# A change to a kernel

A Trainium2 kernel in raw Bass. Each change is traced through the code before it is run; then its result is given, and at the end why.

## The inputs

From the reference program:

~~~python
kernel_name = 'mk_macaron_d1_jaxref_r8_9120e1'
_drawn_inputs = setup_inputs
def setup_inputs(seed: int=0):
    np.random.seed(seed)
    _w = jnp.asarray
    def _L0_attn_setup():
        import jax, jax.numpy as jnp
        import numpy as np
        import math
        NUM_HEADS = 16
        ROPE_BASE = 10000.0
        def _rope_cos_sin(seq_len, head_dim, dtype):
            half = head_dim // 2
            inv_freq = 1.0 / ROPE_BASE ** (jnp.arange(0, head_dim, 2, dtype=jnp.float32) / head_dim)
            t = jnp.arange(seq_len, dtype=jnp.float32)
            freqs = jnp.einsum('i,j->ij', t, inv_freq)
            cos = jnp.cos(freqs).astype(dtype)[None, None]
            sin = jnp.sin(freqs).astype(dtype)[None, None]
            return (cos, sin)
        def _apply_rope(x, cos, sin):
            half = x.shape[-1] // 2
            x1, x2 = (x[..., :half], x[..., half:])
            return jnp.concatenate([x1 * cos - x2 * sin, x2 * cos + x1 * sin], axis=-1)
        key = jax.random.key(seed)
        ks = jax.random.split(key, 5)
        B, S, H = (2, 256, 256)
        scale = 1.0 / math.sqrt(H)
        return {'hidden_states': jax.random.normal(ks[0], (B, S, H), dtype=jnp.float32), 'Wq': jax.random.normal(ks[1], (H, H), dtype=jnp.float32) * scale, 'Wk': jax.random.normal(ks[2], (H, H), dtype=jnp.float32) * scale, 'Wv': jax.random.normal(ks[3], (H, H), dtype=jnp.float32) * scale, 'Wo': jax.random.normal(ks[4], (H, H), dtype=jnp.float32) * scale}
    _L0_attn_in = _L0_attn_setup()
    def _L0_ffn_setup():
        import jax, jax.numpy as jnp
        import numpy as np
        B, S, D = (2, 128, 256)
        E, F, TOP_K = (8, 176, 2)
        key = jax.random.key(seed)
        k1, k2, k3, k4, k5 = jax.random.split(key, 5)
        scale = 0.02
        return {'hidden_states': jax.random.normal(k1, (B, S, D), jnp.float32), 'gate_w': jax.random.normal(k2, (E, D), jnp.float32) * scale, 'w_gate': jax.random.normal(k3, (E, D, F), jnp.float32) * scale, 'w_up': jax.random.normal(k4, (E, D, F), jnp.float32) * scale, 'w_down': jax.random.normal(k5, (E, F, D), jnp.float32) * scale}
    _L0_ffn_in = _L0_ffn_setup()
    _d = {'L0_attn_hidden_states': _L0_attn_in['hidden_states'], 'L0_attn_Wq': _L0_attn_in['Wq'], 'L0_attn_Wk': _L0_attn_in['Wk'], 'L0_attn_Wv': _L0_attn_in['Wv'], 'L0_attn_Wo': _L0_attn_in['Wo'], 'L0_ffn_gate_w': _L0_ffn_in['gate_w'], 'L0_ffn_w_gate': _L0_ffn_in['w_gate'], 'L0_ffn_w_up': _L0_ffn_in['w_up'], 'L0_ffn_w_down': _L0_ffn_in['w_down']}
    _x0 = _d['L0_attn_hidden_states']
    _d['L0_attn_hidden_states'] = jax.random.normal(jax.random.fold_in(jax.random.key(seed), 1), (4, 1024, 256), dtype=_x0.dtype)
    del _x0
    return _d
def setup_inputs(seed=0):
    import zlib
    import numpy as np
    out = dict(_drawn_inputs(seed))
    spreads = {}
    factors = {'L0_ffn_gate_w': 6.682,
     'L0_ffn_w_gate': 5.861,
     'L0_ffn_w_up': 5.803,
     'L0_ffn_w_down': 5.792}
    for name, (base, spread) in spreads.items():
        noise = np.random.default_rng([zlib.crc32(name.encode()), seed]).standard_normal(out[name].shape)
        drawn = base * np.exp(spread * noise) if base else spread * noise
        out[name] = jnp.asarray(drawn.astype(out[name].dtype))
    for name, factor in factors.items():
        out[name] = (out[name] * factor).astype(out[name].dtype)
    return out
~~~

## The kernel

This version passes the check below. Parts that the changes do not touch are left out, as marked.

~~~python
from contextlib import ExitStack
import numpy as np
import concourse.bass as bass
from concourse import mybir
from concourse.alu_op_type import AluOpType as ALU
F32 = mybir.dt.float32
F32R = mybir.dt.float32r
BF16 = mybir.dt.bfloat16
I32 = mybir.dt.int32
U32 = mybir.dt.uint32
ACT = mybir.ActivationFunctionType
AX = mybir.AxisListType
P = 128
B, S, D = 4, 1024, 256
T = B * S
NT = T // P
TB = S // P
KD = D // P
E, F, TOPK = 8, 176, 2
FH = F // 2
SLOT_TILES = TOPK * NT + E - 1
LOT = 16
DEEP = 8
EPS = 1e-5
NH, HD = 16, 16
HG = 4
# ... lines 27 to 35 stand in the diff
CONST_N = sum(w for _, w in CONST_WIDTHS)
def constants():
    c = np.zeros((P, CONST_N), np.float32)
    def put(name, value):
        at, w = CONST_AT[name]
        c[:, at:at + w] = np.broadcast_to(np.asarray(value, np.float32).reshape(-1, w), (P, w))
    p = np.arange(P)
    put("ident", np.eye(P))
    put("before", (p[:, None] < p[None, :]))
    mask = np.zeros((P, 512), np.float32)
    mask[:, 384:] = np.where(p[None, :] <= p[:, None], 0.0, NEG)
    put("mask", mask)
    inv_freq = (np.float32(1.0) / np.float32(10000.0) ** (np.arange(0, HD, 2, dtype=np.float32) / np.float32(HD))).astype(np.float32)
    pos = (np.arange(NT)[None, :] % TB * P + p[:, None]).astype(np.float32)
    angle = (pos[:, :, None] * inv_freq).astype(np.float32)
    cos, sin = np.cos(angle), np.sin(angle)
    put("cos", np.concatenate([cos, cos], axis=2).reshape(P, -1))
    put("sin", np.concatenate([-sin, sin], axis=2).reshape(P, -1))
# ... lines 54 to 59 stand in the diff
    def __init__(self, eng, sem):
        self.eng, self.sem, self.n = eng, sem, 0
    def inc(self, ins):
        ins.then_inc(self.sem, 1)
        self.n = self.n + 1
    def wait(self):
        self.eng.wait_ge(self.sem, self.n)
    def then_wait(self, ins):
        self.inc(ins)
        self.wait()
class Moments:
    def __init__(self, dve, sem, stats, mv, x_sb, variance, mean):
        self.dve, self.sem, self.stats, self.mv, self.x_sb, self.variance, self.mean = dve, sem, stats, mv, x_sb, variance, mean
    def tile(self, t, u):
        self.dve.bn_stats(self.stats[:, u, :], self.x_sb[:, t, :]).then_inc(self.sem, 1)
    def four(self, i, var_ready):
        dve = self.dve
        dve.wait_ge(self.sem, 8 * i + 4)
        at = 4 * (i % 2)
        for u in range(4):
            dve.bn_aggr(self.mv[:, at + u, :], self.stats[:, at + u, :]).then_inc(self.sem, 1)
        dve.wait_ge(self.sem, 8 * i + 8)
        dve.tensor_scalar(self.variance[:, 4 * i:4 * i + 4], self.mv[:, at:at + 4, 1], EPS, None, ALU.add)
        dve.tensor_scalar(self.mean[:, 4 * i:4 * i + 4], self.mv[:, at:at + 4, 0], -1.0, None, ALU.mult).then_inc(var_ready, 1)
    def eight(self, i):
        dve = self.dve
        dve.wait_ge(self.sem, 16 * i + 8)
        for u in range(8):
            dve.bn_aggr(self.mv[:, u, :], self.stats[:, u, :]).then_inc(self.sem, 1)
        dve.wait_ge(self.sem, 16 * i + 16)
        dve.tensor_scalar(self.variance[:, bass.ds(8 * i, 8)], self.mv[:, :, 1], EPS, None, ALU.add)
        dve.tensor_scalar(self.mean[:, bass.ds(8 * i, 8)], self.mv[:, :, 0], -1.0, None, ALU.mult)
def norm_factors(pool, own, minus_half, rstd, nmr, moments):
    own.then_wait(pool.memset(minus_half[:], -0.5))
    for i in range(NT // 8):
        eight = slice(8 * i, 8 * i + 8)
        own.then_wait(pool.tensor_tensor(rstd[:, eight], rstd[:, eight], minus_half[:], ALU.pow))
        pool.tensor_tensor(nmr[:, eight], nmr[:, eight], rstd[:, eight], ALU.mult).then_inc(moments, 1)
# ... lines 98 to 108 left out
def ffn_phase(nc, tag, cst, x_sb, rstd, nmr, w_mix, gate_sb, w_gate, w_up, w_down, xn_dram, y_dram, spare, out):
    ctx = ExitStack()
    with Semaphores(nc) as sems, ctx:
# ... lines 112 to 115 left out
        def sem(name):
            return sems.new(f"{tag}_{name}")
        carved = [0]
        def carve(rows, *shape):
            n = int(np.prod(shape))
            at, carved[0] = carved[0], carved[0] + n
            assert carved[0] <= T // P * D
# ... lines 123 to 126 left out
        dn_hi = sb("dn_hi", [FH, E, 2, D], F32R)
        dn_lo = sb("dn_lo", [FH, E, 2, D], F32R)
        gu_raw = carve(P, 2, KD, 2 * F)
        dn_raw = carve(FH, 2, 2, D)
# ... lines 131 to 137 left out
        best = sb("best", [P, TOPK, NT])
        is_best = sb("is_best", [P, NT, E])
        others = sb("others", [P, NT, E])
        chosen = sb("chosen", [P, TOPK, NT])
# ... lines 142 to 144 left out
        hot = sb("hot", [P, TOPK, E, NT])
# ... lines 146 to 150 left out
        work = sb("work", [P, SLOT_TILES * E])
# ... lines 152 to 155 left out
        EIGHTS = SLOT_TILES // 8 + 2
# ... lines 157 to 159 left out
        slot_f = sb("slot_f", [P, TOPK * NT])
        slot_i = sb("slot_i", [P, TOPK * NT], I32)
        slot_ji = sb("slot_ji", [P, TOPK * NT], I32)
        slot_pi = sb("slot_pi", [P, TOPK * NT], I32)
        slot_j = sb("slot_j", [P, TOPK * NT], BF16)
        slot_p = sb("slot_p", [P, TOPK * NT], BF16)
        count_lot = sb("count_lot", [P, P, LOT], BF16)
        tile256 = sb("tile256", [P, TOPK * NT], BF16)
        at_tile = sb("at_tile", [P, 2, 2 * SLOT_TILES, LOT], BF16)
# ... lines 169 to 172 left out
        empty = sb("empty", [P, SLOT_TILES])
        low = sb("low", [P, SLOT_TILES])
        pair_i = sb("pair_i", [P, SLOT_TILES], I32)
        token_i = sb("token_i", [P, SLOT_TILES], I32)
        xg_at = carved[0]
        xg = carve(P, DEEP, D)
        xT_hi = sb("xT_hi", [P, 2, KD, P], F32R)
        xT_lo = sb("xT_lo", [P, 2, KD, P], F32R)
        sg = sb("sg", [P, 2, F])
        h = sb("h", [P, 2, F])
        hT_hi = sb("hT_hi", [FH, 2, 2, P], F32R)
        hT_lo = sb("hT_lo", [FH, 2, 2, P], F32R)
        carved[0] = 0
        y_sb = carve(P, DEEP, D)
        carved[0] = xg_at
        xn = carve(P, 8, D)
        carved[0] = 0
        yb = carve(P, 8, TOPK, D)
        ps_xT = [pb(f"ps_xT{i}", [P, KD, P]) for i in range(2)]
        ps_gu = [pb(f"ps_gu{i}", [P, 4 * P]) for i in range(2)]
        ps_hT_bank = [pb(f"ps_hT{i}", [P, 2, P]) for i in range(2)]
        ps_hT = [bank[0:FH, :, :] for bank in ps_hT_bank]
        ps_y = [pb(f"ps_y{i}", [P, D]) for i in range(2)]
        ps_turn = [bank[:, :, :] for bank in ps_xT + ps_hT_bank]
        ps_lgT = [bank[0:E, :] for bank in ps_gu]
        ps_lg = ps_y[0][:, 0:NT * E].rearrange("p (t e) -> p t e", e=E)
        ps_before = ps_gu[1][:, 0:E * NT].rearrange("p (e t) -> p e t", e=E)
        ps_total = ps_gu[0][:, 0:E * NT].rearrange("p (e t) -> p e t", e=E)
        ps_owner = ps_y[1][:, 0:2 * SLOT_TILES]
        gu_in = [sem(f"gu_in{i}") for i in range(2)]
        dn_in = [sem(f"dn_in{i}") for i in range(2)]
        w_parts, w_own = sem("w_parts"), sem("w_own")
        stats_own, moments = sem("stats_own"), sem("moments")
        lgT_ready, lg_ready, count_ready = sem("lgT_ready"), sem("lg_ready"), sem("count_ready")
        xn_ready, xn_turned, xnT_ready, logits_done = sem("xn_ready"), sem("xn_turned"), sem("xnT_ready"), sem("logits_done")
        xn_stored = [sem(f"xn_stored{i}") for i in range(8)]
        dve_own, gap_ready, egap_ready = sem("dve_own"), sem("gap_ready"), sem("egap_ready")
        hot_ready, ranks_ready = sem("hot_ready"), sem("ranks_ready")
        one_hot_ready, one_hot_used, owner_ready = sem("one_hot_ready"), sem("one_hot_used"), sem("owner_ready")
        slots_ready, experts_ready, pool_init = sem("slots_ready"), sem("experts_ready"), sem("pool_init")
        gathered = [sem(f"gathered{i}") for i in range(DEEP)]
        scattered = [sem(f"scattered{i}") for i in range(DEEP)]
        xT_ready, xhi_ready, xlo_ready = sem("xT_ready"), sem("xhi_ready"), sem("xlo_ready")
        gu_ready, sg_ready, h_ready = sem("gu_ready"), sem("sg_ready"), sem("h_ready")
        hT_ready, hhi_ready, hlo_ready = sem("hT_ready"), sem("hhi_ready"), sem("hlo_ready")
        y_ready, y_out = sem("y_ready"), sem("y_out")
        y_in = [sem(f"y_in{i}") for i in range(8)]
        mixed, mix_own = sem("mixed"), sem("mix_own")
        out_stored = sem("out_stored")
        block = ctx.enter_context(nc.Block())
        def gu_src(w, e):
            return w[e, :, :].rearrange("(k p) f -> p k f", p=P)
        def expert_steps(eng, step):
            for j in range(SLOT_TILES + 2):
                step(j, j % 4)
        def is_tile(j):
            return not isinstance(j, int) or 0 <= j < SLOT_TILES
        def is_token_tile(t):
            return not isinstance(t, int) or 0 <= t < NT
        @block.sync
        def _(sp):
            def load_weights(e):
                if e >= 2:
                    sp.wait_ge(w_parts, 2 * (e - 1))
                sp.dma_start(gu_raw[:, e % 2, :, 0:F], gu_src(w_gate, e)).then_inc(gu_in[e % 2], 16)
                sp.dma_start(gu_raw[:, e % 2, :, F:2 * F], gu_src(w_up, e)).then_inc(gu_in[e % 2], 16)
                sp.dma_start(dn_raw[:, e % 2, :, :], w_down[e, :, :].rearrange("(c p) d -> p c d", p=FH)).then_inc(dn_in[e % 2], 16)
            load_weights(0)
            load_weights(1)
# ... lines 242 to 247 stand in the diff
                sp.wait_ge(scattered[q], 16 * len(range(q, SLOT_TILES, DEEP)))
            if out is not None:
                for t in range(NT):
                    sp.wait_ge(mixed, t - 7 + 8)
                    sp.dma_start(yb[:, t % 8, :, :].rearrange("p c d -> p (c d)"),
                                 y_dram[t * P * TOPK:(t + 1) * P * TOPK, :].rearrange("(p c) d -> p (c d)", c=TOPK)
                                 ).then_inc(y_in[t % 8], 16)
                for q in range(4):
                    sp.wait_ge(mixed, 8 + 8 * (q + 1))
                    sp.dma_start(out[q * 8 * P:(q + 1) * 8 * P, :].rearrange("(t p) d -> p t d", p=P),
                                 x_sb[:, 8 * q:8 * q + 8, :]).then_inc(out_stored, 16)
                sp.wait_ge(out_stored, 64)
        @block.gpsimd
        def _(pool):
            own = Own(pool, w_own)
            norm_factors(pool, own, minus_half, rstd, nmr, moments)
            for e in range(E):
                pool.wait_ge(gu_in[e % 2], 32 * (e // 2 + 1))
                own.then_wait(pool.tensor_copy(gu_hi[:, e, :, :], gu_raw[:, e % 2, :, :]))
                pool.tensor_tensor(gu_lo[:, e, :, :], gu_raw[:, e % 2, :, :], gu_hi[:, e, :, :].bitcast(F32),
                                   ALU.subtract).then_inc(w_parts, 1)
                pool.wait_ge(dn_in[e % 2], 16 * (e // 2 + 1))
                own.then_wait(pool.tensor_copy(dn_hi[:, e, :, :], dn_raw[:, e % 2, :, :]))
# ... lines 271 to 289 stand in the diff
                    gather((j + DEEP + 1) % DEEP, token)
                if pair is not None:
                    scatter(j - 2, (j - 2) % DEEP, pair)
            def fixed_step(j):
                step(j, j % 4, token_i[:, j + DEEP + 1:j + DEEP + 2] if is_tile(j + DEEP + 1) else None, pair_i[:, j - 2:j - 1] if is_tile(j - 2) else None)
            for j in range(-DEEP - 1, SLOT_TILES + 2):
                fixed_step(j)
        @block.vector
        def _(dve):
            dve.sem_inc(mixed, 8)
            own = Own(dve, dve_own)
            def copy_turned(t):
                i, u = t // 4, t % 4
                dve.wait_ge(xn_turned, t + 1)
                if u == 0:
                    wait(dve, logits_done, i - 1)
                dve.tensor_copy(xnT[:, i % 2, :, u * P:(u + 1) * P], ps_turn[u]).then_inc(xnT_ready, 1)
            def copy_logits(i):
                dve.wait_ge(logits_done, i + 1)
                wait(dve, lg_ready, i - 1)
                dve.tensor_copy(lgT[:, i % 2, :], ps_lgT[i % 2]).then_inc(lgT_ready, 1)
            for i in range(NT // 4 + 1):
                for u in range(4):
                    if i < NT // 4:
                        copy_turned(4 * i + u)
                    if u == 1 and i > 0:
                        copy_logits(i - 1)
            own.inc(dve.tensor_copy(before_bf[:], cst("before")))
            own.then_wait(dve.memset(ones_bf[:], 1.0))
            by_tile = [P, NT, E]
            below = cst("below").unsqueeze(1).to_broadcast(by_tile)
            def over_experts(x):
                return x.unsqueeze(2).to_broadcast(by_tile)
            def choose(c, logits):
                own.then_wait(dve.tensor_reduce(best[:, c, :], logits, AX.X, ALU.max))
                own.then_wait(dve.tensor_tensor(is_best[:], logits, over_experts(best[:, c, :]), ALU.is_equal))
                own.then_wait(dve.tensor_tensor(is_best[:], is_best[:], below, ALU.mult))
                own.then_wait(dve.tensor_reduce(chosen[:, c, :], is_best[:], AX.X, ALU.min))
                own.then_wait(dve.tensor_tensor(hot[:, c, :, :].rearrange("p e t -> p t e"), below, over_experts(chosen[:, c, :]), ALU.is_equal))
            dve.wait_ge(lg_ready, NT // 4)
            choose(0, ps_lg)
            own.then_wait(dve.scalar_tensor_tensor(others[:], hot[:, 0, :, :].rearrange("p e t -> p t e"), NEG, ps_lg, ALU.mult, ALU.add))
# ... lines 332 to 335 left out
            own.then_wait(dve.tensor_scalar(den[:], egap[:], 1.0, None, ALU.add))
            own.then_wait(dve.reciprocal(gap[:], den[:]))
            own.inc(dve.tensor_scalar(w_mix[:, 0, :], gap[:], 0.5, None, ALU.mult))
            own.inc(dve.scalar_tensor_tensor(w_mix[:, 1, :], egap[:], 0.5, gap[:], ALU.mult, ALU.mult))
            dve.wait_ge(ranks_ready, 1)
            ones_t = ones_bf[:, 0:NT]
            for e in range(E):
                own.inc(dve.tensor_tensor_scan(running[:, e, :], ones_t, ps_total[:, e, :], 0.0, ALU.mult, ALU.add))
            own.wait()
            own.inc(dve.tensor_scalar(n_pairs[:], running[:, :, NT - 1], float(P - 1), None, ALU.add))
            own.then_wait(dve.tensor_tensor(base[:], running[:], ps_total, ALU.subtract))
            own.inc(dve.tensor_scalar(n_pairs[:], n_pairs[:], 7, None, ALU.logical_shift_right))
            own.then_wait(dve.tensor_tensor(base[:], ps_before, base[:], ALU.add))
            own.then_wait(dve.tensor_copy(n_tiles[:], n_pairs[:]))
            own.then_wait(dve.tensor_tensor_scan(last_tile[:], ones_bf[:, 0:E], n_tiles[:], 0.0, ALU.mult, ALU.add))
            own.then_wait(dve.tensor_tensor(first_tile[:], last_tile[:], n_tiles[:], ALU.subtract))
            own.then_wait(dve.scalar_tensor_tensor(base[:], first_tile[:].unsqueeze(2).to_broadcast([P, E, NT]), float(P), base[:],
                                                   ALU.mult, ALU.add))
            own.then_wait(dve.tensor_tensor(hot[:].rearrange("p c e t -> p c (e t)"), hot[:].rearrange("p c e t -> p c (e t)"),
                                            base[:].rearrange("p e t -> p (e t)").unsqueeze(1).to_broadcast([P, TOPK, E * NT]), ALU.mult))
            own.then_wait(dve.tensor_reduce(slot_f[:].rearrange("p (c t) -> p c t", c=TOPK), hot[:].rearrange("p c e t -> p c t e"), AX.X, ALU.add))
            own.then_wait(dve.tensor_copy(slot_i[:], slot_f[:]))
            own.inc(dve.tensor_scalar(slot_ji[:], slot_i[:], 7, None, ALU.logical_shift_right))
            own.then_wait(dve.tensor_scalar(slot_pi[:], slot_i[:], P - 1, None, ALU.bitwise_and))
            own.inc(dve.tensor_copy(slot_j[:], slot_ji[:]))
            own.then_wait(dve.tensor_copy(slot_p[:], slot_pi[:]))
            dve.wait_ge(count_ready, 2)
            for lot in range(TOPK * NT // LOT):
                b, of = lot % 2, slice(LOT * lot, LOT * (lot + 1))
                hit, by_tile_no = at_tile[:, b, SLOT_TILES:2 * SLOT_TILES, :], at_tile[:, b, 0:SLOT_TILES, :]
                per_tile = [P, SLOT_TILES, LOT]
                wait(dve, one_hot_used, lot - 1)
                own.then_wait(dve.tensor_tensor(hit, count_lot[:, 0:SLOT_TILES, :], slot_j[:, of].unsqueeze(1).to_broadcast(per_tile), ALU.is_equal))
                own.then_wait(dve.tensor_tensor(by_tile_no, hit, tile256[:, of].unsqueeze(1).to_broadcast(per_tile), ALU.mult))
                dve.tensor_scalar(hit, hit, cst("low")[:, LOT * lot // NT:LOT * lot // NT + 1], None, ALU.mult).then_inc(one_hot_ready, 1)
                dve.tensor_tensor(at_row[:, b, :, :], count_lot[:], slot_p[:, of].unsqueeze(1).to_broadcast([P, P, LOT]),
# ... lines 372 to 378 stand in the diff
            tiles = cst("count")[:, 0:SLOT_TILES]
            begun_j = work[:].rearrange("p (j e) -> p j e", e=E)
            own.then_wait(dve.tensor_tensor(begun_j, tiles.unsqueeze(2).to_broadcast([P, SLOT_TILES, E]),
                                            first_tile[:].unsqueeze(1).to_broadcast([P, SLOT_TILES, E]), ALU.is_ge))
            own.then_wait(dve.memset(expert_f[:], 1.0))
            flat = expert_f[:].rearrange("p i k -> p (i k)")
            own.then_wait(dve.tensor_reduce(flat[:, 2:2 + SLOT_TILES], begun_j, AX.X, ALU.add))
            own.then_wait(dve.tensor_scalar(flat, flat, -1.0, None, ALU.add))
            number = expert_f[:, :, 7]
            for k in range(6, -1, -1):
                own.then_wait(dve.scalar_tensor_tensor(packed_f[:, k % 2, :], number, 8.0, expert_f[:, :, k], ALU.mult, ALU.add))
                number = packed_f[:, k % 2, :]
            dve.tensor_copy(packed[:], number).then_inc(experts_ready, 1)
            def x_low(j, b):
                dve.wait_ge(xhi_ready, j + 1)
                wait(dve, gu_ready, j - 1)
                dve.tensor_tensor(xT_lo[:, b, :, :], ps_xT[b][:], xT_hi[:, b, :, :].bitcast(F32), ALU.subtract).then_inc(xlo_ready, 1)
            def h_product(j, b):
                dve.wait_ge(sg_ready, j + 1)
                wait(dve, hT_ready, j - 1)
                dve.tensor_tensor(h[:, b, :], ps_gu[b][:, F:2 * F], sg[:, b, :], ALU.mult).then_inc(h_ready, 1)
            def h_low(j, b):
                dve.wait_ge(hhi_ready, j + 1)
                wait(dve, y_ready, j - 1)
                dve.tensor_tensor(hT_lo[:, b, :, :], ps_hT[b], hT_hi[:, b, :, :].bitcast(F32), ALU.subtract).then_inc(hlo_ready, 1)
            def steps(j, u):
                b = u % 2
                if is_tile(j):
                    h_product(j, b)
                if is_tile(j - 1):
                    h_low(j - 1, 1 - b)
                if is_tile(j + 2):
                    x_low(j + 2, b)
            x_low(0, 0)
            x_low(1, 1)
            expert_steps(dve, steps)
            def mix(t, u, c):
                dve.scalar_tensor_tensor(x_sb[:, t, :], yb[:, u, c, :], w_mix[:, c, bass.ds(t, 1)], x_sb[:, t, :],
                                         ALU.mult, ALU.add).then_inc(mixed if c else mix_own, 1)
            def mix_step(t, u):
                dve.wait_ge(y_in[u], 2 * (t - u) + 16)
                mix(t, u, 0)
                if t > 0:
                    dve.wait_ge(mix_own, t)
                    mix(t - 1, (u - 1) % 8, 1)
            if out is not None:
                for t in range(NT):
                    mix_step(t, t % 8)
                dve.wait_ge(mix_own, NT)
                mix(NT - 1, 7, 1)
        @block.scalar
        def _(act):
# ... lines 431 to 437 stand in the diff
                normalise(t, t % 8)
            act.activation(count_lot[:], cst("count").unsqueeze(2).to_broadcast([P, P, LOT]), ACT.Copy).then_inc(count_ready, 1)
            act.activation(tile256[:], cst("tile256"), ACT.Copy).then_inc(count_ready, 1)
            act.wait_ge(gap_ready, 1)
            act.activation(egap[:], gap[:], ACT.Exp).then_inc(egap_ready, 1)
            def x_high(j, b):
                act.wait_ge(xT_ready, j + 1)
                wait(act, gu_ready, j - 1)
                act.activation(xT_hi[:, b, :, :], ps_xT[b][:], ACT.Copy).then_inc(xhi_ready, 1)
            def y_copy(j, u):
                act.wait_ge(y_ready, j + 1)
                wait(act, scattered[u], 16 * (j // DEEP))
                act.activation(y_sb[:, u, :], ps_y[u % 2][:], ACT.Copy).then_inc(y_out, 1)
            def silu(j, b):
                act.wait_ge(gu_ready, j + 1)
                wait(act, h_ready, j - 1)
                act.activation(sg[:, b, :], ps_gu[b][:, 0:F], ACT.Silu).then_inc(sg_ready, 1)
            def h_high(j, b):
                act.wait_ge(hT_ready, j + 1)
                wait(act, y_ready, j - 1)
                act.activation(hT_hi[:, b, :, :], ps_hT[b], ACT.Copy).then_inc(hhi_ready, 1)
            def steps(j, u):
                b = u % 2
                if is_tile(j):
                    silu(j, b)
                if is_tile(j - 1):
                    h_high(j - 1, 1 - b)
                if is_tile(j + 2):
                    x_high(j + 2, b)
                if is_tile(j - 2):
                    y_copy(j - 2, (j - 2) % DEEP)
            x_high(0, 0)
# ... lines 470 to 472 left out
        def _(pe):
            ident = cst("ident")
            def turn(t):
                pe.wait_ge(xn_ready, t + 1)
                wait(pe, xnT_ready, t - 3)
                for k in range(KD):
                    mm = pe.transpose(ps_turn[t % 4][:, k, :], xn[:, t % 8, k * P:(k + 1) * P], ident)
# ... lines 480 to 502 left out
            for i in range(TOPK * NT):
                lot, b = i // LOT, i // LOT % 2
                pe.wait_ge(one_hot_ready, 2 * lot + 2)
                mm = pe.matmul(ps_owner, at_row[:, b, :, i % LOT], at_tile[:, b, :, i % LOT], start=(i == 0), stop=(i == TOPK * NT - 1))
                if i % LOT == LOT - 1:
                    mm.then_inc(one_hot_used if i < TOPK * NT - 1 else owner_ready, 1)
            pe.wait_ge(experts_ready, 1)
            pe.wait_ge(w_parts, 2 * E)
            def turn_x(j, u):
                b = u % 2
                pe.wait_ge(gathered[u], 16 * (j // DEEP + 1))
                wait(pe, xlo_ready, j - 1)
                for k in range(KD):
                    mm = pe.transpose(ps_xT[b][:, k, :], xg[:, u, k * P:(k + 1) * P], ident)
                mm.then_inc(xT_ready, 1)
            def gate_up(j, e, b):
# ... lines 519 to 521 left out
                for k in range(KD):
                    for x_part, w_part in ((xT_hi, gu_hi), (xT_hi, gu_lo), (xT_lo, gu_hi)):
                        n += 1
                        mm = pe.matmul(ps_gu[b][:, 0:2 * F], x_part[:, b, k, :], w_part[:, bass.ds(e, 1), k, :].rearrange("p a f -> p (a f)"),
# ... lines 526 to 533 left out
            def down(j, e, b):
# ... lines 535 to 537 left out
                for c in range(2):
                    for h_part, w_part in ((hT_hi, dn_hi), (hT_hi, dn_lo), (hT_lo, dn_hi)):
                        n += 1
                        mm = pe.matmul(ps_y[b][:], h_part[:, b, c, :], w_part[:, bass.ds(e, 1), c, :].rearrange("p a f -> p (a f)"),
                                       start=(n == 1), stop=(n == 6))
                mm.then_inc(y_ready, 1)
            def experts(i):
                _, values = nc.values_load_multi_w_load_instructions(packed[0:1, bass.ds(i, 2)], engines=[mybir.EngineType.PE],
# ... lines 546 to 563 left out
            for i in range(SLOT_TILES // 8):
                eight(i)
            eight(SLOT_TILES // 8, SLOT_TILES % 8 + 2)
def known(n, *values):
    return isinstance(n, int) and n in values
def wait(eng, semaphore, value):
    if not isinstance(value, int) or value > 0:
        eng.wait_ge(semaphore, value)
# ... lines 572 to 576 left out
UNITS2 = [(half, j, max(HALF * half, P * j), HALF * (half + 1) - max(HALF * half, P * j), pair)
          for half in range(2) for j in range(4 * half + 4) for pair in range(2)]
# ... lines 579 to 621 left out
class Stacks:
# ... lines 623 to 641 left out
    def load(self, sp, g, b, which=range(6)):
        issue = 0
        for qk, stack in ((0, self.q[b]), (1, self.k[b])):
            parts = self.qk_dram.rearrange("z b c (f r) s -> z (b c f) r s", f=2)[:, bass.ds((g // NG) * 2 * NG + g % NG + qk * NG, 1), :, :]
# ... lines 646 to 652 left out
def projection_phase(nc, cst, x_sb, rstd, nmr, w_mix, y_dram, v_sb, qkv_hi, qkv_lo, qk_dram, stacks):
    ctx = ExitStack()
    with Semaphores(nc) as sems, ctx:
# ... lines 656 to 659 left out
        def sem(name):
            return sems.new(f"p_{name}")
        QK = 2 * D
        minus_half = sb("minus_half", [P, 4])
        yb = sb("yb", [P, YB, TOPK, D])
        stats, mv = sb("stats", [P, 8, 6]), sb("mv", [P, 8, 2])
        xn = sb("xn", [P, 2, D])
# ... lines 667 to 675 left out
        ps_v = [pb(f"ps_v{i}", [P, D]) for i in range(2)]
# ... lines 677 to 694 left out
        def _(sp):
            def load_y(t):
                wait(sp, mixed, t - YB + 1)
                sp.dma_start(yb[:, t % YB, :, :].rearrange("p c d -> p (c d)"),
                             y_dram[t * P * TOPK:(t + 1) * P * TOPK, :].rearrange("(p c) d -> p (c d)", c=TOPK)).then_inc(y_in[t % YB], 16)
            def store(pair):
                b, u = pair // (TB // 2), pair % (TB // 2)
                sp.wait_ge(rlo_ready, 2 * pair + 2)
                for part, rT in enumerate((rT_hi, rT_mid, rT_lo)):
                    to = qk_dram[part, b, :, :, 2 * P * u:2 * P * (u + 1)]
                    sp.dma_start(to.rearrange("c r s -> r c s"), rT[:, pair % RTS, :, :]).then_inc(stored[pair % RTS], 16)
# ... lines 706 to 723 left out
        def _(pool):
            own = Own(pool, pool_own)
            own.then_wait(pool.memset(minus_half[:], -0.5))
# ... lines 727 to 729 left out
            def norm_factors_of(i):
                four = slice(4 * i, 4 * i + 4)
                pool.wait_ge(var_ready, i + 1)
                own.then_wait(pool.tensor_tensor(rstd[:, four], rstd[:, four], minus_half[:], ALU.pow))
                pool.tensor_tensor(nmr[:, four], nmr[:, four], rstd[:, four], ALU.mult).then_inc(moments, 1)
# ... lines 735 to 754 left out
        def _(dve):
# ... lines 756 to 759 left out
            def turn_angles(t, b):
# ... lines 761 to 763 left out
                cos = cst("cos").rearrange("p (t d) -> p t d", d=HD)[:, bass.ds(t, 1), :].to_broadcast(halves)
                sin = cst("sin").rearrange("p (t d) -> p t d", d=HD)[:, bass.ds(t, 1), :].to_broadcast(halves)
                x = ps_qk[b][:].rearrange("p (h d) -> p h d", d=HD)
                dve.tensor_tensor(by_cos[:, b, :].rearrange("p (h d) -> p h d", d=HD), x, cos, ALU.mult)
                y = by_sin[:, b, :].rearrange("p (h d) -> p h d", d=HD)
                dve.tensor_tensor(y[:, :, 0:HD // 2], x[:, :, HD // 2:HD], sin[:, :, 0:HD // 2], ALU.mult)
                dve.tensor_tensor(y[:, :, HD // 2:HD], x[:, :, 0:HD // 2], sin[:, :, HD // 2:HD], ALU.mult).then_inc(angled, 1)
# ... lines 771 to 776 left out
            def mix_second(t):
                dve.wait_ge(begun, t + 1)
                dve.scalar_tensor_tensor(x_sb[:, t, :], yb[:, t % YB, 1, :], w_mix[:, 1, t:t + 1], x_sb[:, t, :],
                                         ALU.mult, ALU.add).then_inc(mixed, 1)
# ... lines 781 to 798 left out
        def _(act):
# ... lines 800 to 803 left out
            def normalise(t, b):
                act.wait_ge(moments, t // 4 + 1)
                wait(act, xT_ready, t - 1)
                act.activation(xn[:, b, :], x_sb[:, t, :], ACT.Identity, bias=nmr[:, bass.ds(t, 1)], scale=rstd[:, bass.ds(t, 1)]).then_inc(xn_ready, 1)
# ... lines 808 to 811 left out
            def v_copy(t, b):
                act.wait_ge(qkv_ready, t + 1)
                act.activation(v_sb[:, bass.ds(t // TB, 1), :, bass.ds(t % TB, 1), :].rearrange("p b g t d -> p (b t) g d"),
# ... lines 815 to 839 left out
        def _(pe):
            ident = cst("ident")
            def turn_x(t, b):
                pe.wait_ge(xn_ready, t + 1)
                wait(pe, xlo_ready, t - 1)
                for k in range(KD):
                    mm = pe.transpose(ps_xT[b][:, k, :], xn[:, b, k * P:(k + 1) * P], ident)
                mm.then_inc(xT_ready, 1)
            def project(t, b):
# ... lines 849 to 852 left out
                for k in range(KD):
                    for x_part, w_part in ((xT_hi, qkv_hi), (xT_hi, qkv_lo), (xT_lo, qkv_hi)):
                        n += 1
                        pe.matmul(ps_qk[b][:], x_part[:, b, k, :], w_part[:, k, 0:QK], start=(n == 1), stop=(n == 3 * KD))
                        mm = pe.matmul(ps_v[b][:], x_part[:, b, k, :], w_part[:, k, QK:QK + D], start=(n == 1), stop=(n == 3 * KD))
# ... lines 858 to 873 left out
def attention_phase(nc, cst, v_sb, stacks):
    ctx = ExitStack()
    with Semaphores(nc) as sems, ctx:
# ... lines 877 to 880 left out
        def sem(name):
            return sems.new(f"a_{name}")
# ... lines 883 to 923 left out
        def passed_in(g):
# ... lines 925 to 927 left out
            for x in PASSED:
                steps.append([])
                for kind, ahead, r in x:
                    if exists(g + ahead):
                        steps[-1].append((kind, ahead, r, number + k, (bank + k) % 3))
# ... lines 933 to 951 left out
        def _(pool):
            def copy_v(g, b):
                wait(pool, pv_done, NV * (g - 1))
                pool.tensor_copy(v_st[b % 2][:, :, :, 0:HD],
                                 v_sb[:].rearrange("p b g t d -> p (b g) t d")[:, bass.ds(g, 1), :, :]
                                 .rearrange("p o t (h d) -> p (o t) h d", d=HD)).then_inc(v_copied, 1)
            copy_v(0, 0)
            zero = pool.to_reg(0.0)
# ... lines 960 to 969 left out
        def _(dve):
            def read_unit(b, r, n, bank):
# ... lines 972 to 977 left out
                if k0 + nk == P * (i + 1):
                    dve.tensor_tensor_reduce(unused[:, bank, 0:nk], ps, cst("mask")[:, HALF - nk:HALF], 1.0, NEG, ALU.add, ALU.max, at).then_inc(taken, 1)
# ... lines 980 to 985 left out
            def rows_of_max(g, n, bank):
                dve.wait_ge(passed, n + 1)
                turned = ps_m[bank][0:HG * TB, 0:P]
                dve.tensor_scalar(max_row[:, 0, :], turned, -1.0, None, ALU.mult).then_inc(max_high, 1)
                dve.wait_ge(max_high, g + 1)
                dve.scalar_tensor_tensor(max_row[:, 1, :], turned, -1.0, max_row[:, 0, :], ALU.mult, ALU.subtract).then_inc(taken, 1)
                dve.wait_ge(taken, n + 1)
                dve.sem_inc(max_row_ready, 1)
            def divide(g, half, n, bank):
# ... lines 995 to 999 left out
                to = v_sb[:].rearrange("p b g t d -> p (b g) t d")[:, bass.ds(g, 1), 4 * half:4 * half + 4, :]
                to = to.rearrange("p o t (h d) -> p (o t) h d", d=HD)
                dve.tensor_tensor(to, sums[:, :, :, 0:HD], recip[:, half, :, :].unsqueeze(3).to_broadcast([P, 4, HG, HD]), ALU.mult).then_inc(taken, 1)
# ... lines 1003 to 1010 left out
            def group(g, b):
                for step in passed_in(g):
                    for kind, ahead, r, n, bank in step:
                        if kind == "scores":
                            read_unit((b + ahead) % RING, r, n, bank)
                        elif kind == "sums":
# ... lines 1017 to 1022 left out
        def _(act):
# ... lines 1024 to 1027 left out
            def group(g, b):
                for s, (half, j, q0, nq, pair) in enumerate(UNITS2):
# ... lines 1030 to 1040 left out
        def _(pe):
            ident = cst("ident")
# ... lines 1043 to 1054 left out
            def second_unit(g, b, s):
                half, j, q0, nq, pair = UNITS2[s]
                if not (is_first(g) and s < 2):
                    pe.wait_ge(exp_done, N2 * g + s - 1)
                for n in range(2):
                    h = 2 * pair + n
# ... lines 1061 to 1090 left out
            def group(g, b):
                def pass_on(step):
                    for kind, ahead, r, n, bank in step:
                        to = (b + ahead) % RING
                        if kind == "scores":
# ... lines 1096 to 1098 left out
                        elif kind == "sums":
# ... lines 1100 to 1121 left out
def output_phase(nc, cst, x_sb, variance, mean, v_sb, wo_hi, wo_lo, out):
    ctx = ExitStack()
    with Semaphores(nc) as sems, ctx:
# ... lines 1125 to 1128 left out
        def sem(name):
            return sems.new(f"o_{name}")
        cx = sb("cx", [P, 4, D])
# ... lines 1132 to 1137 left out
        ps_o = [pb(f"ps_o{i}", [P, D]) for i in range(2)]
# ... lines 1139 to 1159 left out
        def _(pe):
            def turn(t, b):
                pe.wait_ge(cx_ready, t + 1)
                wait(pe, clo_ready, t - 3)
                for k in range(KD):
                    mm = pe.transpose(ps_cT[b][:, k, :], cx[:, b, k * P:(k + 1) * P], cst("ident"))
# ... lines 1166 to 1185 left out
        def _(act):
            def fetch(t, b):
                wait(act, cT_ready, t - 3)
                act.activation(cx[:, b, :].rearrange("p (a g d) -> p a g d", a=1, g=NG),
                               v_sb[:, bass.ds(t // TB, 1), :, bass.ds(t % TB, 1), :].rearrange("p b g t d -> p (b t) g d"),
# ... lines 1191 to 1204 left out
        def _(dve):
            def low(t, u):
# ... lines 1207 to 1213 left out
            def step(i, u):
                t = 8 * i + u
                if is_tile(t):
                    low(t, u % 4)
# ... lines 1218 to 1231 left out
def setup_phase(nc, consts, x, gate_w, wq, wk, wv, wo, const_sb, x_sb, gate_sb, qkv_hi, qkv_lo, wo_hi, wo_lo, variance, mean):
    ctx = ExitStack()
    with ctx:
        raw = ctx.enter_context(nc.sbuf_tensor("s_raw", [P, 4, 2, D], F32))
        gate_raw = ctx.enter_context(nc.sbuf_tensor("s_gate_raw", [E, D], F32))
# ... lines 1237 to 1248 left out
        def cst(name):
            at, w = CONST_AT[name]
            return const_sb[:, at:at + w]
        def parts(m):
            if m == 3:
                return wo_hi[:], wo_lo[:]
            return qkv_hi[:, :, m * D:(m + 1) * D], qkv_lo[:, :, m * D:(m + 1) * D]
# ... lines 1256 to 1272 left out
        def _(pe):
            pe.wait_ge(consts_in, 16)
            pe.wait_ge(w_in[4], 16)
            for k in range(KD):
                mm = pe.transpose(ps_gate[:, k, :], gate_raw[:, k * P:(k + 1) * P], cst("ident")[0:E, 0:E])
            mm.then_inc(turned, 1)
            for m in range(4):
                pe.wait_ge(w_in[m], 16)
                for k in range(KD):
                    for c in range(2):
                        mm = pe.transpose(ps[m][:, k, c, :], raw[:, m, c, k * P:(k + 1) * P], cst("ident"))
                mm.then_inc(turned, 1)
        @block.vector
        def _(dve):
            moments_of = Moments(dve, stats_own, stats, mv, x_sb, variance, mean)
            for q in range(4):
                dve.wait_ge(x_in[q], 16)
                for u in range(8):
                    moments_of.tile(8 * q + u, u)
                moments_of.eight(q)
            dve.wait_ge(turned, 1)
            dve.tensor_copy(gate_sb[:], ps_gate[:])
            for m in range(4):
                dve.wait_ge(hi_done, m + 1)
                hi, lo = parts(m)
                dve.tensor_tensor(lo.rearrange("p k (c o) -> p k c o", c=2), ps[m][:],
                                  hi.bitcast(F32).rearrange("p k (c o) -> p k c o", c=2), ALU.subtract).then_inc(lo_done, 1)
def program(nc, consts, x, gate_w, w_gate, w_up, w_down, wq, wk, wv, wo, out, phases=("ffn1", "attn", "ffn2")):
    ctx = ExitStack()
    with ctx:
        def sb(name, shape, dt=F32):
            return ctx.enter_context(nc.sbuf_tensor(name, shape, dt))
        x = x.rearrange("b s d -> (b s) d")
        out = out.rearrange("b s d -> (b s) d")
        const_sb = sb("const_sb", [P, CONST_N])
# ... lines 1308 to 1315 stand in the diff
            return const_sb[:, at:at + w]
        v_sb = sb("v_sb", [P, B, NG, TB, HG * HD])
        spare = v_sb[:].rearrange("p b g t d -> p (b g t d)")
        x_sb = sb("x_sb", [P, NT, D])
        rstd, nmr = sb("rstd", [P, NT]), sb("nmr", [P, NT])
        w_mix = sb("w_mix", [P, TOPK, NT])
        setup_phase(nc, consts, x, gate_w, wq, wk, wv, wo, const_sb, x_sb, gate_sb, qkv_hi, qkv_lo, wo_hi, wo_lo, rstd, nmr)
        last = phases[-1]
        if "ffn1" in phases:
            ffn_phase(nc, "f1", cst, x_sb, rstd, nmr, w_mix, gate_sb, w_gate, w_up, w_down, xn_dram, y_dram, spare, out if last == "ffn1" else None)
        if "attn" in phases:
            with Semaphores(nc) as sems, ExitStack() as stacks_ctx:
                stacks = Stacks(stacks_ctx, nc, sems, qk_dram)
                projection_phase(nc, cst, x_sb, rstd, nmr, w_mix, y_dram, v_sb, qkv_hi, qkv_lo, qk_dram, stacks)
                attention_phase(nc, cst, v_sb, stacks)
            output_phase(nc, cst, x_sb, rstd, nmr, v_sb, wo_hi, wo_lo, out if last == "attn" else None)
        if "ffn2" in phases:
            ffn_phase(nc, "f2", cst, x_sb, rstd, nmr, w_mix, gate_sb, w_gate, w_up, w_down, xn_dram, y_dram, spare, out)
INPUTS = ["L0_attn_hidden_states", "L0_ffn_gate_w", "L0_ffn_w_gate", "L0_ffn_w_up", "L0_ffn_w_down",
          "L0_attn_Wq", "L0_attn_Wk", "L0_attn_Wv", "L0_attn_Wo"]
def kernel(**inputs):
    import concourse.bacc as bacc
    from concourse.bass_utils import run_bass_kernel_spmd
    nc = bacc.Bacc("TRN2", target_bir_lowering=False, num_devices=1)
    arrays = {"consts": constants()}
    arrays.update({name: np.ascontiguousarray(inputs[name]) for name in INPUTS})
    args = [nc.dram_tensor(name, a.shape, mybir.dt.from_np(a.dtype), kind="ExternalInput").ap() for name, a in arrays.items()]
    out = nc.dram_tensor("out", (B, S, D), F32, kind="ExternalOutput").ap()
    program(nc, *args, out)
    return run_bass_kernel_spmd(nc, [arrays], core_ids=[0]).results[0]["out"]
~~~

## The check

Each version is built for the chip and then run in the instruction-level simulator with its race detector on. The run must end, and the outputs must be finite and agree with the reference within bounds. A version can fail by a data race, a semaphore race, a deadlock, NaN or inf, wrong values, a read of memory that it has not written, or a refusal by the build. The simulator fills memory that was never written with NaN and refuses most reads of bytes that still belong to an earlier tile.

## Change 1, to the kernel above

~~~diff
--- before.py
+++ after.py
@@ -27,9 +27,8 @@
 NG = NH // HG
 HALF = 512
 NEG = -3.0e38
-EMPTY = 1.0e6
 CONST_WIDTHS = [("ident", 128), ("before", 128), ("mask", 512), ("cos", NT * HD), ("sin", NT * HD),
-                ("below", E), ("count", 128), ("tile256", TOPK * NT), ("low", TOPK)]
+                ("below", E), ("count", 128), ("tile256", TOPK * NT), ("low", TOPK), ("past", 1)]
 CONST_AT = {}
 for _name, _w in CONST_WIDTHS:
     CONST_AT[_name] = (sum(w for _, w in CONST_WIDTHS[:len(CONST_AT)]), _w)
@@ -54,6 +53,7 @@
     put("below", np.arange(E) - E)
     put("count", np.arange(128))
     put("tile256", np.tile(TOPK * P * np.arange(NT), TOPK))
+    put("past", TOPK * T + 1 + p[:, None])
     put("low", TOPK * p[:, None] + np.arange(TOPK)[None, :] + 1)
     return c
 class Own:
@@ -242,6 +242,8 @@
             for t in range(NT):
                 sp.wait_ge(xn_ready, t + 1)
                 sp.dma_start(xn_dram[t * P:(t + 1) * P, :], xn[:, t % 8, :]).then_inc(xn_stored[t % 8], 16)
+                if t == 0:
+                    sp.dma_start(xn_dram[T:T + P // TOPK, :], xn[0:P // TOPK, 0, :]).then_inc(xn_stored[0], 16)
                 if t % 5 == 4 and t // 5 + 2 < E:
                     load_weights(t // 5 + 2)
             for q in range(DEEP):
@@ -271,19 +273,16 @@
                 pool.tensor_tensor(dn_lo[:, e, :, :], dn_raw[:, e % 2, :, :], dn_hi[:, e, :, :].bitcast(F32),
                                    ALU.subtract).then_inc(w_parts, 1)
             for u in range(8):
-                pool.wait_ge(xn_stored[u], 16 * (NT // 8))
+                pool.wait_ge(xn_stored[u], 16 * (NT // 8 + (u == 0)))
             pool.wait_ge(xn_turned, NT)
             pool.memset(xg, 0.0).then_inc(pool_init, 1)
             pool.wait_ge(pool_init, 1)
             pool.wait_ge(slots_ready, 1)
-            last_token, last_pair = pool.to_reg(T - 1), pool.to_reg(TOPK * T - 1)
             def gather(slot, token):
-                pool.indirect_dma_start(xg[:, slot, :], None, xn_dram, bass.IndirectOffsetOnAxis(ap=token, axis=0),
-                                        bounds_check=last_token, oob_is_err=False).then_inc(gathered[slot], 16)
+                pool.indirect_dma_start(xg[:, slot, :], None, xn_dram, bass.IndirectOffsetOnAxis(ap=token, axis=0)).then_inc(gathered[slot], 16)
             def scatter(j, slot, pair):
                 pool.wait_ge(y_out, j + 1)
-                pool.indirect_dma_start(y_dram, bass.IndirectOffsetOnAxis(ap=pair, axis=0), y_sb[:, slot, :], None,
-                                        bounds_check=last_pair, oob_is_err=False).then_inc(scattered[slot], 16)
+                pool.indirect_dma_start(y_dram, bass.IndirectOffsetOnAxis(ap=pair, axis=0), y_sb[:, slot, :], None).then_inc(scattered[slot], 16)
             def step(j, u, token, pair):
                 if token is not None:
                     wait(pool, xT_ready, j + 2)
@@ -372,7 +371,7 @@
                                   ALU.is_equal).then_inc(one_hot_ready, 1)
             dve.wait_ge(owner_ready, 1)
             in_tile = ps_owner[:, SLOT_TILES:2 * SLOT_TILES]
-            own.then_wait(dve.tensor_scalar(empty[:], in_tile, 0.0, EMPTY, ALU.is_equal, ALU.mult))
+            own.then_wait(dve.tensor_scalar(empty[:], in_tile, 0.0, cst("past"), ALU.is_equal, ALU.mult))
             own.then_wait(dve.scalar_tensor_tensor(low[:], in_tile, -1.0, empty[:], ALU.add, ALU.add))
             own.then_wait(dve.tensor_tensor(pair_i[:], ps_owner[:, 0:SLOT_TILES], low[:], ALU.add))
             dve.tensor_scalar(token_i[:], pair_i[:], 1, None, ALU.logical_shift_right).then_inc(slots_ready, 1)
@@ -431,7 +430,7 @@
             def normalise(t, u):
                 if u == 0:
                     act.wait_ge(moments, t // 8 + 1)
-                wait(act, xn_stored[u], 16 * (t // 8))
+                wait(act, xn_stored[u], 16 * (t // 8 + (u == 0)) if t >= 8 else 0)
                 wait(act, xn_turned, t - 7)
                 act.activation(xn[:, u, :], x_sb[:, t, :], ACT.Identity, bias=nmr[:, t:t + 1], scale=rstd[:, t:t + 1]).then_inc(xn_ready, 1)
             for t in range(NT):
@@ -1308,8 +1307,8 @@
         gate_sb = sb("gate_sb", [P, KD, E])
         qkv_hi, qkv_lo = (sb(f"qkv_{p}", [P, KD, 3 * D], F32R) for p in ("hi", "lo"))
         wo_hi, wo_lo = (sb(f"wo_{p}", [P, KD, D], F32R) for p in ("hi", "lo"))
-        xn_dram = nc.dram_tensor("xn_dram", [T, D], F32, kind="Internal").ap()
-        y_dram = nc.dram_tensor("y_dram", [T * TOPK, D], F32, kind="Internal").ap()
+        xn_dram = nc.dram_tensor("xn_dram", [T + P // TOPK, D], F32, kind="Internal").ap()
+        y_dram = nc.dram_tensor("y_dram", [T * TOPK + P, D], F32, kind="Internal").ap()
         qk_dram = nc.dram_tensor("qk_dram", [3, B, 2 * KD, P, S], BF16, kind="Internal").ap()
         def cst(name):
             at, w = CONST_AT[name]
~~~

### Trace

1. The diff, hunk by hunk.
 - Constants: `EMPTY` goes, and `("past", 1)` joins at the end of `CONST_WIDTHS`.
 - `constants()`: `put("past", TOPK * T + 1 + p[:, None])`.
 - SP: after the store of tile 0, a second store of `xn[0:64, 0, :]` to `xn_dram[4096:4160]`, adding 16 to `xn_stored[0]`.
 - Pool: the wait on `xn_stored[0]` becomes 16 * 5. Gather and scatter lose `bounds_check`, and `last_token` and `last_pair` go.
 - DVE: `empty` is multiplied by `cst("past")` instead of `EMPTY`.
 - ACT: the wait on `xn_stored[u]` in `normalise` gets an extra 16 for u = 0.
 - DRAM: `xn_dram` has 4160 rows and `y_dram` has 8320.

2. Is `past` written and shaped before its read? `p[:, None]` is [128, 1], reshaped to (-1, 1) and broadcast to [128, 1]. The slot is last, so no earlier offset moves, and `const_sb` is sized by `CONST_N`, which includes it. `const_sb` grows by 4 bytes per partition. The load line is left out. The pattern is the one used for `low`, loaded in the setup phase. No remaining printed line names `EMPTY`.

3. Is the new scalar legal on VectorE? `tensor_scalar(empty[:], in_tile, 0.0, cst("past"), is_equal, mult)` has one PSUM tensor input, one immediate and one fp32 [P, 1] pointer operand in SBUF. The Trainium skill's VectorE page allows a [P, 1] operand read per partition and says that pointer scalars do not count as tensor inputs. All start at partition 0. It closes.

4. What indices result? For an empty slot, `in_tile` is 0, so `empty` = 8193 + p, `low` = -1 + 8193 + p = 8192 + p, and the by-tile part is 0. `pair_i` = 8192 + p, running 8192 to 8319, and `token_i` = 4096 + p // 2, running 4096 to 4159. For an owned slot, `empty` is 0 and `low` = `in_tile` - 1, as before. All values are exact in fp32. The largest indices equal the last rows of the enlarged tensors, so dropping the bounds check leaves no access outside.

5. Are rows 4096..4159 of `xn_dram` written before a gather reads them? The SP store fills all 64 rows from normalised tile 0, after `sp.wait_ge(xn_ready, 1)`. Pool waits `xn_stored[0]` >= 80: tiles 0, 8, 16 and 24 give 64 and the pad store gives 16, the total ever posted. The pad store has therefore landed, and its read of `xn`, whose bytes `xg` shares, is finished before the memset of `xg`. Closed.

6. Can the two stores on one semaphore satisfy a wait early? At t = 8 ACT waits 16 * (1 + 1) = 32, the full total from tile 0 and the pad store. At t = 16 it waits 48, at t = 24 it waits 64. Tile 8's store follows `xn_ready` 9, hence `normalise(8)`, hence the 32, so no later increment can stand in. At t = 0 the guard gives 0, and `wait` is skipped. For u = 1 to 7 the values are as before. Closed.

7. Within one scatter, are destination rows distinct? Row 8192 + p differs per partition, and owned pairs are unique. The DMA page's warning about repeated indices in one DMA is met.

8. Across scatters: do two tiles with empty slots write the same pad row? `SLOT_TILES` = 64 + 7 = 71 tiles give 9088 slots for 8192 pairs, so 896 slots are empty in total. They previously carried about 1e6 and were skipped by `bounds_check=last_pair, oob_is_err=False`. Now each writes row 8192 + p for its partition p. An expert's last tile is empty at its tail partitions, so partition 127 is empty in nearly every such tile. Tiles after the last used one are empty on all 128 partitions: if 8 partial tiles leave about 64 empty each, that is 512, and the other 384 make 3 wholly empty tiles, say 68, 69 and 70. Each writes all of `y_dram[8192:8320]`.

9. What orders the scatters of tiles 68, 69 and 70? `scatter` waits only `y_out` >= j + 1. `y_copy(j)` waits `scattered[u]` at 16 * (j // DEEP), where `scatter` gets u = (j - 2) % DEEP of its step, so tile j's copy follows the scatter of tile j - 8. For j = 69, slot 5, the wait is 16 * 8, covering tiles 5, 13, ..., 61. Nothing there concerns tile 68. The semaphores `scattered[4]`, `scattered[5]` and `scattered[6]` are separate, and SP waits for them only at the end. The printed part of `step` holds no wait on `scattered`.

10. Does the Pool queue order them? All three scatters are issued from Pool. The Trainium skill's page on DMA states that two DMAs through the same engine are not ordered, that a later one may complete before an earlier write, and that the completion semaphore is the only ordering. Scatter 69 is issued without waiting for scatter 68, and both write the same 128 DRAM rows. That is an unordered write against a write.

11. Could the routing avoid the overlap? It would need 71 used tiles and every pair of partial tiles with a common empty partition at least 8 apart. An expert with fewer than about 900 pairs already places two last tiles closer than 8. With random routing of 4096 tokens over 8 experts, some overlap is close to certain, in `f1` and again in `f2`.

12. Does the overlap harm values? No later load touches rows from 8192: `y_dram[t * P * TOPK:(t + 1) * P * TOPK]` ends at 8192 for t = 31. The contents are finite, from tile 0's rows. The output would be right whichever write lands last. Only the race detector can object, and only if it resolves indirect rows. The passing code also had up to 8 scatters in flight, with disjoint rows, so a detector taking the whole tensor without exempting one queue would have refused it already.

13. Weighing. Indices, semaphore totals, initialised rows and operand legality all close. The one open fault is unordered writes by nearby scatters to the shared pad rows of `y_dram`, which the old bounds check suppressed. A data race is the likeliest first failure. A detector that does not follow indirect destinations, or that treats one DMA queue as ordered, would let the version pass with correct values.

Verdict before the run: it fails with a data race (chance of passing: 42 in 100).

### Result

The version failed with a data race.

~~~text
RaceCondition: Single-core race (core 0)
WRITE(y_dram) without proper synchronization with prior op WRITE(y_dram) that updates f1_scattered1 to 144, but this WRITE only waited on f1_scattered1 >= 128. Both are SDMA packets (numbered per (queue, engine) ring, over the whole run, in the order their producers registered them): prior is packet #136 on SWDGE queue 0 (qPoolDynamic) engine 8; current is packet #137 on SWDGE queue 0 (qPoolDynamic) engine 8: same ring (engine 8), but no packet from #136 up to (not including) #137 carries DMB or WB, and a bit on the later packet itself orders nothing before it. Remedy: DMB or WB on the earlier [cut]
Prior Instruction I-946 :  PL DMACopy out=[dt.float32@y_dram_set:[[256, 8320], [1, 256]]] in=[dt.float32@v_sb_set+256:[[8192, 128], [1, 256]], dt.int32@f1_pair_i_set+65:[[71, 128], [1, 1]], R[Pool_last_index_944]] queue=qPoolDynamic mode=Copy oob_is_err=True cce_op=AluOpType.bypass single_packet=False ant_dge_precooked=False  update:S[f1_scattered1]+=16
Current Instruction I-950 :  PL DMACopy out=[dt.float32@y_dram_set:[[256, 8320], [1, 256]]] in=[dt.float32@v_sb_set+512:[[8192, 128], [1, 256]], dt.int32@f1_pair_i_set+66:[[71, 128], [1, 1]], R[Pool_last_index_948]] queue=qPoolDynamic mode=Copy oob_is_err=True cce_op=AluOpType.bypass single_packet=False ant_dge_precooked=False  update:S[f1_scattered2]+=16
~~~

## Trying a fix

Step 10 found this fault. I-946 scatters tile 65 (`pair_i+65`), raising `f1_scattered1` to 144 = 16 * 9; I-950 scatters tile 66 after only 128, tile 57's total. They are packets 136 and 137; the remedy is cut. Each tile needs its own pad rows.

~~~diff
--- before.py
+++ after.py
@@ -372,8 +372,10 @@
             dve.wait_ge(owner_ready, 1)
             in_tile = ps_owner[:, SLOT_TILES:2 * SLOT_TILES]
-            own.then_wait(dve.tensor_scalar(empty[:], in_tile, 0.0, cst("past"), ALU.is_equal, ALU.mult))
+            own.then_wait(dve.tensor_scalar(low[:], cst("count")[:, 0:SLOT_TILES], float(P), cst("past"), ALU.mult, ALU.add))
+            own.then_wait(dve.scalar_tensor_tensor(empty[:], in_tile, 0.0, low[:], ALU.is_equal, ALU.mult))
             own.then_wait(dve.scalar_tensor_tensor(low[:], in_tile, -1.0, empty[:], ALU.add, ALU.add))
             own.then_wait(dve.tensor_tensor(pair_i[:], ps_owner[:, 0:SLOT_TILES], low[:], ALU.add))
-            dve.tensor_scalar(token_i[:], pair_i[:], 1, None, ALU.logical_shift_right).then_inc(slots_ready, 1)
+            own.then_wait(dve.tensor_scalar(token_i[:], pair_i[:], float(TOPK * T + P - 1), None, ALU.min))
+            dve.tensor_scalar(token_i[:], token_i[:], 1, None, ALU.logical_shift_right).then_inc(slots_ready, 1)
             tiles = cst("count")[:, 0:SLOT_TILES]
             begun_j = work[:].rearrange("p (j e) -> p j e", e=E)
@@ -1309,5 +1311,5 @@
         wo_hi, wo_lo = (sb(f"wo_{p}", [P, KD, D], F32R) for p in ("hi", "lo"))
         xn_dram = nc.dram_tensor("xn_dram", [T + P // TOPK, D], F32, kind="Internal").ap()
-        y_dram = nc.dram_tensor("y_dram", [T * TOPK + P, D], F32, kind="Internal").ap()
+        y_dram = nc.dram_tensor("y_dram", [T * TOPK + SLOT_TILES * P, D], F32, kind="Internal").ap()
         qk_dram = nc.dram_tensor("qk_dram", [3, B, 2 * KD, P, S], BF16, kind="Internal").ap()
         def cst(name):
~~~

An empty slot of tile j now goes to row 8192 + 128 * j + p, at most 17279 in 17280 rows, so no two scatters share a row in either phase. Clamping to 8319 before the shift keeps gathers within the 4160 written rows. SBUF does not grow, and all values stay exact in fp32. The int32 `min` and a second hidden race are the remaining risks. Chance of passing: 88 in 100.

The patched version passed the check.

The run confirms that separate pad rows remove the overlap, and that the int32 `min` works; the patched version was not run on a chip. This cures the fault without added order between scatters. "Each tile needs its own pad rows" is false: the scatter of tile j already follows that of tile j - 8, so eight blocks would do. It gives up 8960 more rows of `y_dram`, and clamped slots now gather row 4159.

## Why change 1 failed

The rule is in the Trainium skill's DMA page: two DMAs through one engine are not ordered; the completion semaphore orders them. Before the change, `bounds_check=last_pair, oob_is_err=False` dropped the empty slots' writes, so scatters in flight together wrote only rows of distinct pairs.

On a chip (not run) the writes are unordered, but the `y_dram` loads end at row 8192, so only the checker objects.

The trace in hindsight. The forecast before the first run was right. Steps 8 to 10 decided it. Step 3 credits the VectorE page with the rule that pointer scalars do not count as tensor inputs; it is the PSUM page that states it, and the operand is legal all the same. The reported pair is not among the 68 to 70 given as an example.

Step 11 is false in "It would need 71 used tiles": 70 can also avoid overlap, if the last expert fills at least 7 tiles exactly, so that tiles 63 to 69 have no empty slot beside the empty tile 70. Its next sentence does not hold for the first expert, which has no earlier last tile before its own.

Step 11's "close to certain" was a guess about routing. The result settles step 13's doubt about one queue: being on one SWDGE ring gives these two writes no exemption. The patched version passes with scatters still in flight together but on disjoint rows, which suggests that indirect rows are resolved.

To carry over. When a bounds check that dropped padding entries of an indirect scatter is replaced by real dump rows, check that scatters in flight together get different dump rows, even if nothing reads them and all are issued from one queue.
